# A change to a kernel

A Trainium2 kernel in raw Bass. Each change is traced through the code before it is run; then its result is given, and at the end why.

## The inputs

The reference program's inputs, by name, type and shape:

~~~text
x: float32 [32, 64, 512]
ctx_768: float32 [32, 512, 384]
mask_BxS2_bf1: bool [32, 512]
L0_xattn_Wq: float32 [512, 512]
L0_xattn_Wk: float32 [384, 512]
L0_xattn_Wv: float32 [384, 512]
L0_xattn_Wo: float32 [512, 512]
L0_attn_wq: float32 [512, 512]
L0_attn_wk: float32 [512, 512]
L0_attn_wv: float32 [512, 512]
L0_attn_wo: float32 [512, 512]
L0_ffn_w_router: float32 [512]
L0_ffn_W1: float32 [512, 2048]
L0_ffn_b1: float32 [2048]
L0_ffn_W2: float32 [2048, 512]
L0_ffn_b2: float32 [512]
~~~

## The kernel

This version passes the check below. Parts that the changes do not touch are left out, as marked.

~~~python
from contextlib import ExitStack
import numpy as np
import concourse.bass as bass
from concourse import mybir
F32 = mybir.dt.float32
F32R = mybir.dt.float32r
U8 = mybir.dt.uint8
ALU = mybir.AluOpType
ACT = mybir.ActivationFunctionType
AX_X = mybir.AxisListType.X
P = 128
HEADS = 16
BIG = 1.0e30
# ... lines 14 to 24 left out
def perceiver_layer(nc, x, ctxT, mask, wq, wk, wv, wo, aq, ak, av, ao, router, w1, b1, w2, b2,
                    cos_tab, sin_tab, causal, same_in, before_in, slot_in, out):
    B, SQ, D = x.shape
    _, C, SK = ctxT.shape
    HD = D // HEADS
    DT, CT, KT = D // P, C // P, SK // P
    G = B * SQ // P
    BPG = P // SQ
    CH = 4
    NCH = G // CH
    PAIRS = HEADS // 2
    SCALE = float(HD) ** -0.5
# ... lines 37 to 39 left out
    with stack:
        def sem(name):
            return stack.enter_context(nc.semaphore(name))
        s_stood = sem("stood")
        def settle(eng):
            eng.sem_inc(s_stood, 1)
        psum = stack.enter_context(nc.psum_tensor("psum", [P, 8, 512], F32))
        bank = [psum[:, i, :] for i in range(8)]
        def at_least(eng, sem, value):
            if not isinstance(value, int) or value > 0:
# ... lines 50 to 64 left out
        wo_h, wo_l = m("wo_h", [P, DT, D], F32R), m("wo_l", [P, DT, D], F32R)
# ... lines 66 to 80 left out
        s_tr, s_hi, s_lo, s_q, s_qe = sem("p1_tr"), sem("p1_hi"), sem("p1_lo"), sem("p1_q"), sem("p1_qe")
        s_wh, s_wl = sem("p1_wh"), sem("p1_wl")
        s_pw = sem("p1_pw")
        m = Map(nc, after_xw)
        xres = m("xres", [P, 1, D], F32)
        KK = m("KK", [P, PAIRS, SK], F32R)
        V_hl = m("V_hl", [P, 2, KT, PAIRS, 2, 2 * HD], F32R)
        prob = m("prob", [P, 2, SK], F32)
# ... lines 89 to 95 stand in the diff
        mask8 = m("mask8", [P, BPG, SK], U8)
        mbias = m("mbias", [P, BPG, SK], F32)
        ctx_at = m.at
        ctx_r = m("ctx_r", [P, CT, SK], F32)
# ... lines 100 to 106 stand in the diff
        s_xr = sem("p2_xres")
        s_z = sem("p2_zero")
        s_cx = sem("p2_cx")
        s_qz = sem("p2_qz")
        s_qd = [sem(f"p2_qd{i}") for i in range(2)]
# ... lines 112 to 120 stand in the diff
        AHEAD = 6
        TILES = KT + DT
        KV_ORDER = [(kind, t) for t in range(DT) for kind in "KV"]
        UPPER, LOWER = slice(0, P // 2), slice(P // 2, P)
        PRODUCTS = 3
        QUADS = SPT // 2
        def quad(m):
            return m % DT, m % QUADS // DT
# ... lines 129 to 134 left out
            kind, t = KV_ORDER[k % TILES]
            return V_hl[:, (k // TILES) % 2, t, :, 1, :] if kind == "V" else k_lo[:, t % 2, :]
        def kv_source(k):
            b = kv_bank(k)
            return b.rearrange("p (a n) -> p a n", a=PAIRS) if KV_ORDER[k % TILES][0] == "V" else b
        def moved(g, k):
# ... lines 141 to 148 stand in the diff
                pe.wait_ge(s_cx, g * (2 * BPG) + 2 * b + 2)
            if not (first and k < 2):
                pe.wait_ge(s_KVl, g * SPT + k - 1)
            for c in range(CT):
                if KV_ORDER[k % TILES][0] == "K":
                    parts = ((wk_h, ctx_h), (wk_l, ctx_h), (wk_h, ctx_l))
# ... lines 155 to 158 left out
                for i, (stat, mov) in enumerate(ops):
                    ins = pe.matmul(kv_bank(k)[:], stat, mov, start=(c == 0 and i == 0),
                                    stop=(c == CT - 1 and i == PRODUCTS - 1))
            ins.then_inc(s_KV, 1)
        def pe_slot(pe, g, j, first=False, last=False, tail=False):
            s = g * SPT + j
            b, p = j // PAIRS, j % PAIRS
            if not tail:
# ... lines 167 to 171 left out
                if not (first and j < 2):
                    pe.wait_ge(s_mx, s - 1)
                for q in (qz_h, qz_l):
                    ins = pe.matmul(S_bank[j % 2][:], q[:, p % 2, p // 2, :, :].rearrange("p a b -> p (a b)"),
                                    KK[:, p, :], start=(q is qz_h), stop=(q is qz_l))
                ins.then_inc(s_S, 1)
                if not (last and j + AHEAD >= SPT):
# ... lines 179 to 185 stand in the diff
                        ins = pe.matmul(Wo_bank[:], o[:, n, :, :].rearrange("p a b -> p (a b)"), w[:, n, :],
                                        start=(n == 0 and i == 0), stop=(n == DT - 1 and i == PRODUCTS - 1))
                ins.then_inc(s_Wo, 1)
            if not (first and j == 0) and not (tail and j > 0):
                pe.wait_ge(s_pn, s)
                if not (first and j <= 2):
                    pe.wait_ge(s_Tl, s - 2)
                for kt in range(KT):
                    ins = pe.transpose(T_bank[(j - 1) % 2][:, kt * P:(kt + 1) * P],
                                       prob[:, (j - 1) % 2, kt * P:(kt + 1) * P], ident[:])
                ins.then_inc(s_T, 1)
            if not (first and j < 3) and not (tail and j > 2):
                x = j - 3
                m = x // 2
                pe.wait_ge(s_Tl, s - 2)
# ... lines 201 to 207 stand in the diff
                for kt in range(KT):
                    ins = pe.matmul(PV_bank[m % 2][:, half],
                                    V_hl[:, x % SPT // PAIRS, kt, x % PAIRS, :, :].rearrange("p a b -> p (a b)"),
                                    PT[:, x % 4, kt, :, :].rearrange("p a b -> p (a b)"),
                                    start=(kt == 0), stop=(kt == KT - 1))
                ins.then_inc(s_PV, 1)
        def act_kv(act, g, k):
            act.wait_ge(s_KV, g * SPT + k + 1)
            if KV_ORDER[k % TILES][0] == "K" and not (isinstance(g, int) and g == 0 and k < 4):
                act.wait_ge(s_kk[k // 2 % 2], moved(g, k))
            act.activation(high_part(k), kv_source(k), ACT.Copy).then_inc(s_KVh, 1)
# ... lines 219 to 227 stand in the diff
                    act.wait_ge(s_PV, s - 5)
# ... lines 229 to 249 stand in the diff
            dve.bn_stats(st1[:], tok[:, bass.ds(g - 1, 1), :].rearrange("p a n -> p (a n)")).then_inc(s3_st, 1)
            dve.wait_ge(s3_st, g)
            settle(dve)
            dve.bn_aggr(mv1[:, 0, :], st1[:]).then_inc(s3_ag, 1)
            dve.wait_ge(s3_ag, g)
            dve.tensor_reduce(mv3[:, bass.ds(g - 1, 1), :].rearrange("p a n -> p (a n)"),
                              mv1[:].rearrange("p a n -> p n a"), AX_X, ALU.max).then_inc(s3_mv, 1)
        def layer_norm(dve, t):
            at_least(dve, s3_xn, t)
            dve.tensor_copy(cur[:, 0:2], mv3[:, bass.ds(t, 1), :].rearrange("p a b -> p (a b)"))
            dve.tensor_copy(cur[:, 2:3], rs3[:, bass.ds(t, 1)]).then_inc(s3_cu, 1)
            dve.wait_ge(s3_cu, t + 1)
            dve.tensor_scalar(xn3[:], tok[:, bass.ds(t, 1), :].rearrange("p a n -> p (a n)"), cur[:, 0:1],
                              cur[:, 2:3], ALU.subtract, ALU.mult).then_inc(s3_xn, 1)
# ... lines 264 to 269 stand in the diff
                    dve.wait_ge(s_T, s - 1)
                if j % PAIRS == 0:
# ... lines 272 to 315 stand in the diff
            n = g * BPG + b
            if not (first and b == 0):
                sp.wait_ge(s_cx, n * 2)
            settle(sp)
            sp.dma_start(ctx_r[:], ctxT[bass.ds(n, 1), :, :].rearrange("a (t p) n -> p (a t) n", p=P))\
                .then_inc(s_raw, 16)
            if not first:
                sp.wait_ge(s_mb, n - 1)
            settle(sp)
            sp.dma_start(mask8[:, b % BPG, :], mask[bass.ds(n, 1), :].broadcast_to([P, SK])).then_inc(s_mraw[b % BPG], 16)
        def sp_keys(sp, g, k):
            sp.wait_ge(s_KVl, g * SPT + k + 1)
            t = KV_ORDER[k % TILES][1]
            settle(sp)
            for rows, part, place in ((UPPER, k_hi, KK[UPPER, 2 * t, :]), (LOWER, k_hi, KK[LOWER, 2 * t + 1, :]),
                                      (UPPER, k_lo, KK[LOWER, 2 * t, :]), (LOWER, k_lo, KK[UPPER, 2 * t + 1, :])):
                sp.dma_start(place.bitcast(F32), part[rows, t % 2, :].bitcast(F32)).then_inc(s_kk[t % 2], 16)
        def sp_queries(sp, g, b, half):
            sp.wait_ge(s_qz, (g * BPG + b) * 16 + half * 8 + 4)
            t = slice(2 * half, 2 * half + 2)
            settle(sp)
            for pl, rows, other in ((0, UPPER, LOWER), (1, LOWER, UPPER)):
                sp.dma_start(qz_h[other, pl, t, :, :].rearrange("p a b c -> p (a b c)").bitcast(F32),
                             qz_h[rows, pl, t, :, :].rearrange("p a b c -> p (a b c)").bitcast(F32))\
                    .then_inc(s_qd[half], 16)
        def sp_tile(sp, g, first, last):
            if not last:
# ... lines 343 to 349 left out
            if not first:
                sp.wait_ge(s_x1, g + 1)
            settle(sp)
            sp.dma_start(xres[:], xt[:, bass.ds(g, 1), :]).then_inc(s_xr, 16)
            if not last:
# ... lines 355 to 357 left out
            if not last:
# ... lines 359 to 362 left out
        def pool_ctx(pool, g, b, first):
# ... lines 364 to 369 left out
            settle(pool)
            pool.tensor_scalar(ctx_h[:, b % 2, :, :], ctx_r[:], 1.0, None, ALU.mult).then_inc(s_cx, 1)
            pool.wait_ge(s_cx, n * 2 + 1)
            settle(pool)
            pool.tensor_tensor(ctx_l[:, b % 2, :, :], ctx_r[:], ctx_h[:, b % 2, :, :].bitcast(F32),
                               ALU.subtract).then_inc(s_cx, 1)
        def pool_q(pool, g, b, half, first, last):
            n = g * BPG + b
            if not (first and b == 0):
                pool.wait_ge(s_S, n * PAIRS - 4 + 4 * half)
            qt = tok[:, bass.ds(g, 1), :].rearrange("p a (n b q) -> p (a n) b q", n=DT, b=BPG)
            t = slice(2 * half, 2 * half + 2)
            for low in (0, 1):
                for r in range(4):
                    rows = slice(r * HD, (r + 1) * HD)
                    src, dst = qt[rows, t, b, :], qz_h[rows, r // 2, t, r % 2, :]
                    if low or r:
                        pool.wait_ge(s_qz, n * 16 + half * 8 + 4 * low + r)
                    elif half == 0:
                        pool.wait_ge(s_mb, n + 1)
                    elif not last or b < BPG - 1:
                        pool.wait_ge(s_cx, n * 2 + 4)
                    settle(pool)
                    if low:
                        ins = pool.tensor_tensor(qz_l[rows, r // 2, t, r % 2, :], src, dst.bitcast(F32), ALU.subtract)
# ... lines 395 to 397 left out
        def pool_mask(pool, g, b, first):
            n = g * BPG + b
            pool.wait_ge(s_mraw[b], g * 16 + 16)
            if not first:
                pool.wait_ge(s_mx, (n - 1) * PAIRS)
            if not (first and b == 0):
                pool.wait_ge(s_qz, n * 16)
            settle(pool)
# ... lines 406 to 416 stand in the diff
                if not (first and b == 0):
                    pool_mask(pool, g, b, first)
                    pool_q(pool, g, b, 0, first, last)
                if not first:
                    pool_outputs(pool, g, b * 2 - 3, (g * BPG + b) * 16 + 8)
                if not (last and b == BPG - 1):
                    pool_ctx(pool, g, b + 1, first)
                pool_q(pool, g, b, 1, first, last)
# ... lines 425 to 437 left out
        rope = m("rope", [P, 2, HD], F32)
        cmask = m("cmask", [P, SQ], F32)
# ... lines 440 to 451 left out
        with nc.Block() as block:
# ... lines 453 to 464 left out
            def _(pool):
# ... lines 466 to 472 left out
                def split(i, r, h, l):
                    pool.wait_ge(s_wkv[i], 16)
                    pool.tensor_scalar(h[:], r[:], 1.0, None, ALU.mult).then_inc(s_pw, 1)
                    pool.wait_ge(s_pw, 2 * i + 1)
                    pool.tensor_tensor(l[:], r[:], h[:].bitcast(F32), ALU.subtract).then_inc(s_pw, 1)
# ... lines 478 to 485 left out
                pool.wait_ge(s_qe, DT)
                pool_q(pool, 0, 0, 0, True, False)
            @block.vector
            def _(dve):
# ... lines 490 to 501 left out
                def normalize(c):
                    if c >= 1:
                        dve.wait_ge(s_tr, DT * c)
                    for t in range(CH):
                        dve.tensor_scalar(xn[:, t, :], tok[:, c * CH + t, :], mv[:, t, 0:1], rstd[:, t:t + 1],
                                          ALU.subtract, ALU.mult).then_inc(s_xn, 1)
                def low(c, k):
                    dve.wait_ge(s_hi, DT * c + k + 1)
                    dve.tensor_tensor(xnT_l[:, k, :], bank[k][:], xnT_h[:, k, :].bitcast(F32),
                                      ALU.subtract).then_inc(s_lo, 1)
                deviations(0)
                normalize(0)
                for k in range(DT):
                    dve.wait_ge(s_wh, k + 1)
                    dve.tensor_tensor(wq_l[:, k, :], wq_r[:, k, :], wq_h[:, k, :].bitcast(F32),
                                      ALU.subtract).then_inc(s_wl, 1)
                    low(0, k)
                deviations(1)
                normalize(1)
                for c in range(1, NCH):
                    low(c, 0)
                    low(c, 1)
# ... lines 524 to 526 left out
                    low(c, 2)
                    low(c, 3)
            @block.scalar
            def _(act):
# ... lines 531 to 533 left out
                def deviation(c):
                    act.wait_ge(s_var, CH * (c + 1))
                    act.activation(rstd[:], mv[:, :, 1], ACT.Sqrt, bias=epsb[:]).then_inc(s_sd, 1)
                def high(c, k):
# ... lines 538 to 540 left out
                    act.activation(xnT_h[:, k, :], bank[k][:], ACT.Copy).then_inc(s_hi, 1)
                deviation(0)
                for k in range(DT):
                    act.wait_ge(s_w[k], 16)
                    act.activation(wq_h[:, k, :], wq_r[:, k, :], ACT.Copy).then_inc(s_wh, 1)
                for k in range(DT):
                    high(0, k)
                deviation(1)
                for c in range(NCH):
                    if c + 1 < NCH:
                        high(c + 1, 0)
                        high(c + 1, 1)
                    if c + 2 < NCH:
                        deviation(c + 2)
                    act.wait_ge(s_q, DT * (c + 1))
# ... lines 556 to 562 stand in the diff
                act.wait_ge(s_qe, DT * NCH)
            @block.tensor
            def _(pe):
                def transpose(c, k):
                    pe.wait_ge(s_xn, CH * (c + 1))
                    if c >= 1:
                        pe.wait_ge(s_lo, DT * (c - 1) + k + 1)
                    for t in range(CH):
                        ins = pe.transpose(bank[k][:, t * P:(t + 1) * P], xn[:, t, k * P:(k + 1) * P], ident[:])
# ... lines 572 to 575 left out
                for c in range(NCH):
                    for k in range(DT):
# ... lines 578 to 580 left out
                        for mt in range(DT):
                            if c >= 1 and k == 0:
                                pe.wait_ge(s_qe, DT * (c - 1) + mt + 1)
                            for w, y in ((wq_h, xnT_h), (wq_h, xnT_l), (wq_l, xnT_h)):
                                ins = pe.matmul(bank[4 + mt][:], w[:, k, mt * P:(mt + 1) * P], y[:, k, :],
# ... lines 586 to 595 left out
        with nc.Block() as block:
            @block.sync
            def _(sp):
                for k in range(0, AHEAD, 2):
                    sp_keys(sp, 0, k)
                tiles(sp, lambda g, first, last: sp_tile(sp, g, first, last))
                sp.wait_ge(s_KV, B * TILES)
                for i, w in enumerate((aq, ak, av)):
                    sp.dma_start(raw3[:, i], w.rearrange("(t p) n -> p t n", p=P)).then_inc(s3_w[i], 16)
                for i in range(BPG):
                    rows = slice(i * SQ, (i + 1) * SQ)
                    sp.dma_start(rope[rows, 0, :], cos_tab).then_inc(s3_c, 16)
                    sp.dma_start(rope[rows, 1, :], sin_tab).then_inc(s3_c, 16)
                    sp.dma_start(cmask[rows, :], causal).then_inc(s3_c, 16)
            @block.gpsimd
            def _(pool):
                tiles(pool, lambda g, first, last: pool_tile(pool, g, first, last))
# ... lines 613 to 617 left out
                pool.tensor_scalar(qw_h[:], raw3[:, 0], 1.0, None, ALU.mult).then_inc(s3_ws, 1)
                pool.wait_ge(s3_ws, 1)
                pool.tensor_tensor(qw_l[:], raw3[:, 0], qw_h[:].bitcast(F32), ALU.subtract).then_inc(s3_ws, 1)
                pool.wait_ge(s3_w[1], 16)
                pool.wait_ge(s3_ws, 2)
                pool.tensor_scalar(kw_h[:], raw3[:, 1], 1.0, None, ALU.mult).then_inc(s3_ws, 1)
            @block.tensor
            def _(pe):
                def tile(g, first, last):
                    for j in range(SPT):
                        pe_slot(pe, g, j, first, last)
                for k in range(2, AHEAD):
                    pe_kv(pe, 0, k, True)
                tiles(pe, tile)
                for j in (0, 1, 2, 6):
                    pe_slot(pe, G, j, tail=True)
            @block.scalar
            def _(act):
                def tile(g, first, last):
                    for j in range(SPT):
                        act_slot(act, g, j, first, last)
# ... lines 639 to 645 stand in the diff
            @block.vector
            def _(dve):
                def tile(g, first, last):
                    for j in range(SPT):
                        dve_slot(dve, g, j, first, last)
                dve.sem_inc(s_x1, 1)
                for k in range(AHEAD):
                    dve_kv(dve, 0, k)
                tiles(dve, tile)
                for j in (0, 1, 2, 3, 7):
                    if j == 7:
# ... lines 657 to 659 left out
                        dve.wait_ge(s_PV, G * SPT)
                        layer_norm(dve, 0)
                    dve_slot(dve, G, j, tail=True)
        KEEP = SQ // 2
# ... lines 664 to 669 left out
        same, before = m("same", [P, P], F32), m("before", [P, P], F32)
# ... lines 671 to 681 left out
        qb = m("qb", [P, DT, BPG, 4, SQ], F32)
        pb_h = m("pb_h", [P, DT, BPG, 2, P], F32R)
        sm = m("sm", [P, 2, DT, 2, BPG, SQ], F32)
# ... lines 685 to 718 left out
        def pe3(pe, t, par):
# ... lines 720 to 730 left out
            if has(t + 1):
# ... lines 732 to 735 left out
                project(pe, bank[2], x3_h[:, nxt, :, :], x3_l[:, nxt, :, :], qw_h, qw_l).then_inc(s3_Q, 1)
# ... lines 737 to 751 left out
            if has(t + 1):
# ... lines 753 to 756 left out
                project(pe, bank[3], x3_h[:, nxt, :, :], x3_l[:, nxt, :, :], kw_h, kw_l).then_inc(s3_K, 1)
# ... lines 758 to 765 left out
            if has(t + 1):
# ... lines 767 to 770 left out
                project(pe, bank[2], x3_h[:, nxt, :, :], x3_l[:, nxt, :, :], vw_h, vw_l).then_inc(s3_V, 1)
# ... lines 772 to 815 left out
        def p_block(h, b):
            rows, heads = slice(b * SQ, (b + 1) * SQ), slice(2 * h, 2 * h + 2)
            return (bank[h][rows, :].rearrange("p (n l c) -> p n l c", n=2, l=2),
                    pb_h[rows, heads, b, :, :], pb_l[rows, heads, b, :, :])
        def act3(act, t, par):
            nxt = 1 - par
            copy = lambda o, i: act.activation(o, i, ACT.Copy)
            if has(t):
# ... lines 824 to 828 left out
                copy(k_T[:].rearrange("p n c -> p (n c)"), bank[1]).then_inc(s3_kT, 1)
            if has(t - 1):
                at_least(act, s3_PV, 2 * t - 2)
                for h in range(2):
                    act.wait_ge(s3_PT, 2 * t - 1 + h)
                    for b in range(BPG):
                        src, high, _ = p_block(h, b)
                        copy(high, src).then_inc(s3_pa, 1)
            if has(t):
                act.wait_ge(s3_su, t + 1)
                s_ = sm[:, par].rearrange("p a b c d -> p (a b c d)")
                act.activation(s_, s_, ACT.Exp).then_inc(s3_ex, 1)
            if has(t - 1):
                at_least(act, s3_Wo, t - 1)
                for pair in range(2):
                    act.wait_ge(s3_PV, 2 * t - 1 + pair)
                    for r in range(4):
                        src, high, _ = o_block(pair, r)
                        copy(high, src).then_inc(s3_oa, 1)
            if has(t + 2):
                act.wait_ge(s3_XT, t + 3)
                at_least(act, s3_V, t + 1)
                copy(x3_h[:, par].rearrange("p n c -> p (n c)"), bank[0]).then_inc(s3_xh, 1)
            if has(t + 1):
# ... lines 853 to 857 left out
                copy(v_h[:, nxt, :], bank[2]).then_inc(s3_vh, 1)
        def rotate_parts(dve, psum_bank, done, pool_sem, pool_count):
            at_least(dve, pool_sem, pool_count)
            p4 = psum_bank.rearrange("p (h i) -> p h i", h=HEADS)
            dve.tensor_tensor(r_cos[:].rearrange("p (h i) -> p h i", h=HEADS), p4,
                              rope[:, 0:1, :].broadcast_to([P, HEADS, HD]), ALU.mult).then_inc(done, 1)
# ... lines 864 to 878 left out
        def act_deviations(act, tiles):
            act.wait_ge(s4_mv, tiles.stop)
            act.activation(rs3[:, tiles], mv3[:, tiles, 1], ACT.Sqrt, bias=epsb[:]).then_inc(s4_sd, 1)
        def dve_deviations(dve, tiles, done):
# ... lines 883 to 885 left out
            dve.scalar_tensor_tensor(out=nmr[:, tiles], in0=mv3[:, tiles, 0], scalar=-1.0, in1=rs3[:, tiles],
                                     op0=ALU.mult, op1=ALU.mult).then_inc(s4_nm, 1)
        MOST, REST = slice(0, G - CH), slice(G - CH, G)
        def dve3(dve, t, par):
# ... lines 890 to 895 left out
            if has(t):
                at_least(dve, s3_PT, 2 * t - 2)
                for n in range(DT):
                    dve.wait_ge(s3_S, 4 * t + n + 1)
                    src = bank[4 + n % 2].rearrange("p (u w) -> p u w", w=P)[:, :, 0:SQ]
                    dve.scalar_tensor_tensor(out=sm[:, par, n].rearrange("p l b k -> p (l b) k"), in0=src,
                                             scalar=SCALE, in1=cmask[:].rearrange("p (a k) -> p a k", a=1)
                                             .broadcast_to([P, 4, SQ]), op0=ALU.mult, op1=ALU.add).then_inc(s3_ms, 1)
# ... lines 904 to 914 left out
            if has(t - 1):
                at_least(dve, s3_PV, 2 * t - 2)
                for h in range(2):
                    for b in range(BPG):
                        src, high, low = p_block(h, b)
                        dve.wait_ge(s3_pa, 4 * (t - 1) + 2 * h + b + 1)
                        dve.tensor_tensor(low, src, high.bitcast(F32), ALU.subtract).then_inc(s3_pd, 1)
            if has(t - 1):
                at_least(dve, s3_Wo, t - 1)
                for pair in range(2):
                    for r in range(4):
                        src, high, low = o_block(pair, r)
                        dve.wait_ge(s3_oa, 8 * (t - 1) + 4 * pair + r + 1)
                        dve.tensor_tensor(low, src, high.bitcast(F32), ALU.subtract).then_inc(s3_od, 1)
            if has(t + 2):
                dve.wait_ge(s3_xh, t + 3)
                dve.tensor_tensor(x3_l[:, par].rearrange("p n c -> p (n c)"), bank[0],
                                  x3_h[:, par].rearrange("p n c -> p (n c)").bitcast(F32),
                                  ALU.subtract).then_inc(s3_xl, 1)
            if has(t + 1):
                dve.wait_ge(s3_vh, t + 2)
                dve.tensor_tensor(v_l[:, nxt, :], bank[2], v_h[:, nxt, :].bitcast(F32), ALU.subtract).then_inc(s3_v, 1)
            if has(t):
                dve.wait_ge(s3_ex, t + 1)
                dve.tensor_reduce(rc3[:, 0, :], sm[:, par].rearrange("p n l b k -> p (n l b) k"), AX_X,
                                  ALU.add).then_inc(s3_sm, 1)
# ... lines 941 to 943 left out
            if isinstance(t, int) and t == 0:
                dve.wait_ge(s3_z, 3)
                dve.wait_ge(s3_wa, 2)
                dve.tensor_tensor(ow_l[:], ow_r[:], ow_h[:].bitcast(F32), ALU.subtract).then_inc(s3_wd, 1)
            if isinstance(t, int) and t == G:
                dve_deviations(dve, MOST, 0)
            if has(t - 1):
                dve.wait_ge(s3_Wo, t)
                dve.tensor_tensor(one_tile(t - 1), bank[3], one_tile(t - 1), ALU.add).then_inc(s3_x, 1)
        def pool3(pool, t, par):
            if has(t + 1):
# ... lines 955 to 957 left out
                pool.tensor_tensor(q_r[:], r_cos[:], r_sin[:], ALU.add).then_inc(s3_aq, 1)
            if has(t):
# ... lines 960 to 962 left out
                pool.tensor_tensor(s_, s_, mx3[:].rearrange("p (u a) -> p u a", a=1).broadcast_to([P, HEADS, SQ]),
                                   ALU.subtract).then_inc(s3_su, 1)
            if has(t + 1):
# ... lines 966 to 968 left out
                pool.tensor_tensor(k_r[:], r_cos[:], r_sin[:], ALU.add).then_inc(s3_ak, 1)
            if has(t):
# ... lines 971 to 973 left out
                pool.tensor_tensor(s_, s_, rc3[:, 1, :].rearrange("p (u a) -> p u a", a=1)
                                   .broadcast_to([P, HEADS, SQ]), ALU.mult).then_inc(s3_pn, 1)
# ... lines 976 to 983 left out
        with nc.Block() as block:
# ... lines 985 to 1003 left out
            def _(dve):
                def low(weights, h, l):
                    dve.tensor_tensor(l[:], raw3[:, weights], h[:].bitcast(F32), ALU.subtract).then_inc(s3_wd, 1)
# ... lines 1007 to 1018 left out
            def _(act):
                act3(act, -2, 0)
                act.wait_ge(s3_w[2], 16)
                act.activation(vw_h[:], raw3[:, 2], ACT.Copy).then_inc(s3_wa, 1)
                act.wait_ge(s3_mv, G)
                act.activation(rs3[:, G - 1:G], mv3[:, G - 1, 1:2], ACT.Sqrt, bias=epsb[:]).then_inc(s3_sd, 1)
# ... lines 1025 to 1065 left out
        def split_high(act, n, e):
            act.wait_ge(s5_w[e], 32 * (n // DEEP + 1) if isinstance(n, int) else (n - e) * (32 // DEEP) + 32)
            at_least(act, s5_Y, n - DEEP + 1)
            act.activation(w_h[:, e], w_r[:, e], ACT.Copy).then_inc(s5_wh, 1)
        def split_low(pool, n, e):
            pool.wait_ge(s5_wh, n + 1)
            settle(pool)
            pool.tensor_tensor(w_l[:, e], w_r[:, e], w_h[:, e].bitcast(F32), ALU.subtract).then_inc(s5_wl, 1)
# ... lines 1074 to 1086 left out
        with nc.Block() as block:
# ... lines 1088 to 1100 left out
            def _(pool):
                def add(c):
                    pool.wait_ge(s4_xn, CH * c + CH)
                    t = tok[:, c * CH:(c + 1) * CH, :]
                    pool.tensor_tensor(t, t, xn4[:, c % XN], ALU.add).then_inc(s4_tk, 1)
# ... lines 1106 to 1111 left out
            def _(dve):
                def scores(c):
                    for t in range(CH):
                        dve.wait_ge(s4_xn, CH * c + t + 1)
                        n = CH * c + t
                        dve.tensor_tensor_reduce(dots[:, t, :], xn4[:, c % XN, t, :], router_sb[:], 1.0, 0.0,
                                                 ALU.mult, ALU.add, s_all[:, n:n + 1]).then_inc(s4_s, 1)
# ... lines 1119 to 1121 left out
                    dve.tensor_tensor(dg[:, c % 2], ident[:].rearrange("p (a n) -> p a n", a=1).broadcast_to([P, CH, P]),
                                      s_all[:, c * CH:(c + 1) * CH].rearrange("p (t a) -> p t a", a=1)
                                      .broadcast_to([P, CH, P]), ALU.mult).then_inc(s4_dg, 1)
                def compare(c):
                    dve.wait_ge(s4_R, c + 1)
                    for t in range(CH):
                        row, own = bank4(c, 0)[:, t * P:(t + 1) * P], s_all[:, c * CH + t:c * CH + t + 1]
                        dve.scalar_tensor_tensor(out=junk[:, 2 * t, :], in0=row, scalar=own, in1=same[:],
                                                 op0=ALU.is_gt, op1=ALU.mult, accum_out=r1[:, t:t + 1]).then_inc(s4_eq, 1)
                        dve.scalar_tensor_tensor(out=junk[:, 2 * t + 1, :], in0=row, scalar=own, in1=before[:],
                                                 op0=ALU.is_equal, op1=ALU.mult, accum_out=r2[:, t:t + 1]).then_inc(s4_eq, 1)
                def one_hot(c):
                    dve.wait_ge(s4_eq, 2 * CH * (c + 1))
                    dve.tensor_tensor(rank[:], r1[:], r2[:], ALU.add).then_inc(s4_rk, 1)
# ... lines 1136 to 1141 left out
                def low(c, h):
                    dve.wait_ge(s4_gh, 2 * c + h + 1)
                    at = slice((2 * c + h) * P, (2 * c + h + 1) * P)
                    dve.tensor_tensor(xs_l[:, :, at], bank4(c, 1 + h).rearrange("p (k n) -> p k n", k=DT),
                                      xs_h[:, :, at].bitcast(F32), ALU.subtract).then_inc(s4_gl, 1)
# ... lines 1147 to 1164 left out
                def split(f, n, e, q):
# ... lines 1166 to 1170 left out
                    dve.tensor_tensor(hid_l[:, e, :], hid[:, e, :], hid_h[:, e, :].bitcast(F32),
                                      ALU.subtract).then_inc(s5_gl, 1)
                    if isinstance(n, int) and n in between:
                        between[n]()
                def update(q):
                    dve.wait_ge(s5_Y, FF * (q + 1))
                    at_least(dve, s5_Sc, TPC * q)
                    for i in range(4):
                        dve.tensor_tensor(y_sb[:, i, :], y_bank[i], b2_sb[:], ALU.add).then_inc(s5_y, 1)
# ... lines 1180 to 1182 left out
                    for t in range(TPC * q, TPC * (q + 1)):
                        dve.wait_ge(s5_Sc, t + 1)
                        dve.scalar_tensor_tensor(out=tok[:, t, :], in0=sc_bank[t % 2], scalar=w_all[:, t:t + 1],
                                                 in1=tok[:, t, :], op0=ALU.mult, op1=ALU.add).then_inc(s5_x, 1)
                ffn_tiles(dve, split, update)
            @block.scalar
            def _(act):
                def normalize(c):
# ... lines 1191 to 1194 left out
                    for t in range(CH):
                        n = CH * c + t
                        act.activation(xn4[:, c % XN, t, :], tok[:, n, :], ACT.Identity, bias=nmr[:, n:n + 1],
                                       scale=rs3[:, n:n + 1]).then_inc(s4_xn, 1)
                def high(c, h):
                    act.wait_ge(s4_G, 2 * c + h + 1)
                    at = slice((2 * c + h) * P, (2 * c + h + 1) * P)
                    act.activation(xs_h[:, :, at], bank4(c, 1 + h).rearrange("p (k n) -> p k n", k=DT),
                                   ACT.Copy).then_inc(s4_gh, 1)
                def one_hots(c):
                    act.wait_ge(s4_T, c + 1)
                    act.activation(ohT[:, c * CH:(c + 1) * CH, :], bank4(c, 3).rearrange("p (k n) -> p k n", k=CH),
                                   ACT.Copy).then_inc(s4_oc, 1)
# ... lines 1208 to 1225 left out
                def gelu(f, n, e, q):
# ... lines 1227 to 1230 left out
                    act.activation(hid[:, e % 2, :], h_bank[e % 2], ACT.Gelu_apprx_tanh,
                                   bias=b1_sb[:, bass.ds(f, 1)]).then_inc(s5_g, 1)
# ... lines 1233 to 1236 left out
            def _(pe):
# ... lines 1238 to 1271 left out
                def hidden(n, e, q):
                    pe.wait_ge(s5_wl, n + 1)
                    at_least(pe, s5_g, n - 1)
                    for k in range(DT):
                        cols = slice(q * 4 * P, (q + 1) * 4 * P)
# ... lines 1277 to 1357 left out
~~~

## The check

Each version is built for the chip and then run in the instruction-level simulator with its race detector on. The run must end, and the outputs must be finite and agree with the reference within bounds. A version can fail by a data race, a semaphore race, a deadlock, NaN or inf, wrong values, a read of memory that it has not written, or a refusal by the build. The simulator fills memory that was never written with NaN and refuses most reads of bytes that still belong to an earlier tile. The race detector takes semaphore waits and drains, with what follows from them, as order. Queue order serves between TensorE's matmuls and transposes, except in the row-tile case below; on another engine it does not order a compute instruction's write after an earlier compute instruction's read, whatever the distance. It also counts as data races, when nothing orders them, two engines on one PSUM bank and 32-partition quadrant, reads included; two matmuls from different row tiles of one tiling mode into one bank and quadrant; and two Pool instructions in which different Q7 cores both read or both write the same 16 partitions, the cores being counted from each operand's start partition. A wait on an engine's compute instruction covers its earlier compute instructions. Most reads of SBUF or PSUM bytes last written under another tensor's name are refused, padding included.

## Change 1, to the kernel above

~~~diff
--- before.py
+++ after.py
@@ -89,7 +89,7 @@
         PT = m("PT", [P, 4, KT, 2, P], F32R)
         PT_end = m.at
         OT_h, OT_l = m("OT_h", [P, DT, BPG, SQ], F32R), m("OT_l", [P, DT, BPG, SQ], F32R)
-        mx, nmx = m("mx", [P, 4], F32), m("nmx", [P, 4], F32)
+        nmx = m("nmx", [P, 4], F32)
         rsum, rinv = m("rsum", [P, 4], F32), m("rinv", [P, 4], F32)
         assert m.at >= end1, (m.at, end1)
         qz_h, qz_l = m("qz_h", [P, 2, DT, 2, SQ], F32R), m("qz_l", [P, 2, DT, 2, SQ], F32R)
@@ -100,7 +100,7 @@
         ctx_h, ctx_l = m("ctx_h", [P, 2, CT, SK], F32R), m("ctx_l", [P, 2, CT, SK], F32R)
         ctx_end = m.at
         k_hi, k_lo = m("k_hi", [P, 2, SK], F32R), m("k_lo", [P, 2, SK], F32R)
-        o_main, o_sum = m("o_main", [P // 2, 2, P], F32), m("o_sum", [P, 2, 2, SQ], F32)
+        o_main, o_low = m("o_main", [P, 2, 2, SQ], F32), m("o_low", [P, 2, 2, SQ], F32)
         assert m.at <= nc.sbuf_usable_end, m.at
         s_raw = sem("p2_ctx")
         s_mraw = [sem(f"p2_mask{i}") for i in range(BPG)]
@@ -112,9 +112,9 @@
         s_kk = [sem(f"p2_kk{i}") for i in range(2)]
         s_mb = sem("p2_mb")
         s_S, s_KV, s_T, s_PV, s_Wo = sem("p2_S"), sem("p2_KV"), sem("p2_T"), sem("p2_PV"), sem("p2_Wo")
-        s_mx, s_nm, s_ex, s_ri, s_pn = sem("p2_mx"), sem("p2_nm"), sem("p2_ex"), sem("p2_ri"), sem("p2_pn")
+        s_mx, s_ex, s_ri, s_pn = sem("p2_mx"), sem("p2_ex"), sem("p2_ri"), sem("p2_pn")
         s_Th, s_Tl, s_KVh, s_KVl = sem("p2_Th"), sem("p2_Tl"), sem("p2_KVh"), sem("p2_KVl")
-        s_Oa, s_Of, s_Oh, s_Ol = sem("p2_Oa"), sem("p2_Of"), sem("p2_Oh"), sem("p2_Ol")
+        s_Om, s_Oc, s_Oh, s_Or, s_Ol = sem("p2_Om"), sem("p2_Oc"), sem("p2_Oh"), sem("p2_Or"), sem("p2_Ol")
         s_x1 = sem("p2_x1")
         S_bank, KV_bank, T_bank, PV_bank, Wo_bank = bank[0:2], bank[2:4], bank[4:6], bank[6:8], bank[6]
         SPT = BPG * PAIRS
@@ -141,8 +141,13 @@
             return (g * BPG + k // TILES) * (64 * DT // 2) + k % TILES // 4 * 64
         def pt_half(j, low):
             return PT[:, j % 4, :, 1 if low else 0, :]
-        def pv_part(m, rows):
-            return PV_bank[m % 2][rows, :].rearrange("p (a l n) -> p a l n", a=2, l=2)
+        def own_part(x, h, low):
+            rows = slice((P // 2 if low else 0) + h * HD, (P // 2 if low else 0) + (h + 1) * HD)
+            half = PV_bank[x // 2 % 2][rows, x % 2 * 2 * P:(x % 2 + 1) * 2 * P]
+            return half.rearrange("p (l h n) -> p l h n", l=2, h=2)[:, :, h, :]
+        def own_place(x, h):
+            rows = slice(x % 2 * 2 * HD + h * HD, x % 2 * 2 * HD + (h + 1) * HD)
+            return rows, x // 4 % 2, x // 2 % 2
         def pe_kv(pe, g, k, first):
             b, t = k // TILES, KV_ORDER[k % TILES][1]
             if k % TILES == 0:
@@ -179,7 +184,9 @@
                     pe_kv(pe, g, j + AHEAD, first)
             if j == 6 and not first:
                 pe.wait_ge(s_Ol, g * DT)
-                pe.wait_ge(s_Of, g * (4 * QUADS) + (0 if tail else 4))
+                if not tail:
+                    pe.wait_ge(s_Om, g * (2 * SPT) + 4)
+                    pe.wait_ge(s_Oc, g * (2 * SPT) + 4)
                 pe.wait_ge(s_x1, g)
                 for n in range(DT):
                     for i, (o, w) in enumerate(((OT_h, wo_h), (OT_l, wo_h), (OT_h, wo_l))):
@@ -201,7 +208,8 @@
                 if x % PAIRS == 0:
                     pe.wait_ge(s_KVl, g * SPT + x + TILES)
                 if x % 2 == 0 and not (first and m < 2):
-                    pe.wait_ge(s_Of, g * (4 * QUADS) + 4 * (m - 1))
+                    pe.wait_ge(s_Om, g * (2 * SPT) + 4 * (m - 1))
+                    pe.wait_ge(s_Oc, g * (2 * SPT) + 4 * (m - 1))
                 if x == 4 and not first:
                     pe.wait_ge(s_x1, g + 1)
                 half = slice(x % 2 * 2 * P, (x % 2 + 1) * 2 * P)
@@ -219,9 +227,14 @@
         def dve_kv(dve, g, k):
             dve.wait_ge(s_KVh, g * SPT + k + 1)
             dve.tensor_tensor(low_part(k), kv_source(k), high_part(k).bitcast(F32), ALU.subtract).then_inc(s_KVl, 1)
+        def outputs_of(j, first, tail):
+            return not (first and j < 4) and not (tail and j > 3)
         def act_slot(act, g, j, first=False, last=False, tail=False):
             s = g * SPT + j
             c = slice(j % 4, j % 4 + 1)
+            x = j - 4
+            if not tail and not (last and j - 1 + AHEAD >= SPT) and not (first and j == 0):
+                act_kv(act, g, j - 1 + AHEAD)
             if not (first and j < 2) and not (tail and j > 1):
                 act.wait_ge(s_T, s - 1)
                 if not (first and j < 6):
@@ -229,21 +242,26 @@
                 act.activation(pt_half(j - 2, False), T_bank[j % 2].rearrange("p (k n) -> p k n", k=KT),
                                ACT.Copy).then_inc(s_Th, 1)
             if not tail:
-                act.wait_ge(s_nm, s + 1)
-                act.activation(prob[:, j % 2, :], prob[:, j % 2, :], ACT.Exp, bias=nmx[:, c], scale=SCALE,
+                act.wait_ge(s_mx, s + 1)
+                act.activation(prob[:, j % 2, :], prob[:, j % 2, :], ACT.Exp, bias=nmx[:, c], scale=-1.0,
                                accum_out=rsum[:, c]).then_inc(s_ex, 1)
-            if not tail and not (last and j - 1 + AHEAD >= SPT) and not (first and j == 0):
-                act_kv(act, g, j - 1 + AHEAD)
+            if outputs_of(j, first, tail):
+                act.wait_ge(s_PV, s - 3)
+                if x % 4 == 0 and not (first and x < 8):
+                    act.wait_ge(s_Ol, g * DT + x // 4 - 1)
+                for h in range(2):
+                    rows, i, q = own_place(x, h)
+                    act.activation(o_low[rows, i, q, :], own_part(x, h, True)[:, 0, :], ACT.Copy).then_inc(s_Oc, 1)
+            if not tail:
+                act.wait_ge(s_ri, s + 1)
+                act.activation(prob[:, j % 2, :], prob[:, j % 2, :], ACT.Copy, scale=rinv[:, c]).then_inc(s_pn, 1)
             if j % 4 == 0 and not (first and j < 8):
                 m = (j - 6) // 2
                 n, odd = quad(m)
-                act.wait_ge(s_Of, g * (4 * QUADS) + 4 * m + 4)
+                act.wait_ge(s_Om, g * (2 * SPT) + 2 * (j - 4))
                 if m == 1 and not first:
                     act.wait_ge(s_Wo, g)
-                act.activation(OT_h[:, n - 1:n + 1, odd, :], o_sum[:, m // 2 % 2, :, :], ACT.Copy).then_inc(s_Oh, 1)
-            if not tail:
-                act.wait_ge(s_ri, s + 1)
-                act.activation(prob[:, j % 2, :], prob[:, j % 2, :], ACT.Copy, scale=rinv[:, c]).then_inc(s_pn, 1)
+                act.activation(OT_h[:, n - 1:n + 1, odd, :], o_main[:, m // 2 % 2, :, :], ACT.Copy).then_inc(s_Oh, 1)
         def dve_stats(dve, g):
             dve.wait_ge(s_x1, g + 1)
             settle(dve)
@@ -264,6 +282,7 @@
         def dve_slot(dve, g, j, first=False, last=False, tail=False):
             s = g * SPT + j
             c = slice(j % 4, j % 4 + 1)
+            x = j - 4
             if not tail:
                 dve.wait_ge(s_S, s + 1)
                 if not (first and j < 2):
@@ -272,44 +291,30 @@
                     dve.wait_ge(s_mb, g * BPG + j // PAIRS + 1)
                 settle(dve)
                 dve.tensor_tensor_reduce(prob[:, j % 2, :], S_bank[j % 2][:], mbias[:, j // PAIRS, :], 1.0,
-                                         -3.0e38, ALU.add, ALU.max, mx[:, c]).then_inc(s_mx, 1)
-                dve.wait_ge(s_mx, s + 1)
-                dve.tensor_scalar(nmx[:, c], mx[:, c], -SCALE, None, ALU.mult).then_inc(s_nm, 1)
+                                         3.0e38, ALU.subtract, ALU.min, nmx[:, c]).then_inc(s_mx, 1)
+                if not (last and j - 1 + AHEAD >= SPT) and not (first and j == 0):
+                    dve_kv(dve, g, j - 1 + AHEAD)
             if j == 7 and not first:
                 dve.wait_ge(s_Wo, g)
                 dve.wait_ge(s_xr, g * 16)
                 dve.tensor_tensor(tok[:, bass.ds(g - 1, 1), :], Wo_bank[:].rearrange("p (a n) -> p a n", a=1),
                                   xres[:], ALU.add).then_inc(s_x1, 1)
-            m = (j - 5) // 2
-            outputs = j % 2 == 1 and not (first and j < 5) and not (tail and j > 3)
-            quads = g * QUADS + m
-            if outputs:
-                dve.wait_ge(s_PV, g * SPT + 2 * m + 2)
-                if not (first and m == 0):
-                    dve.wait_ge(s_Of, g * (4 * QUADS) + 4 * m)
-                dve.tensor_reduce(o_main[:], pv_part(m, UPPER).rearrange("p a l n -> p a n l"), AX_X,
-                                  ALU.add).then_inc(s_Oa, 1)
             if not (first and j < 2) and not (tail and j > 1):
                 dve.wait_ge(s_Th, s - 1)
                 dve.tensor_tensor(pt_half(j - 2, True), T_bank[j % 2].rearrange("p (k n) -> p k n", k=KT),
                                   pt_half(j - 2, False).bitcast(F32), ALU.subtract).then_inc(s_Tl, 1)
-            if outputs:
-                dve.wait_ge(s_Oa, quads + 1)
-                if m % 2 == 0 and not (first and m < 4):
-                    dve.wait_ge(s_Ol, (g * QUADS + m) // 2 - 1 if isinstance(g, int) else g * DT + (m // 2 - 1))
-                for a in range(2):
-                    for h in range(2):
-                        rows, cols = slice(h * HD, (h + 1) * HD), slice(h * SQ, (h + 1) * SQ)
-                        low = slice(P // 2 + h * HD, P // 2 + (h + 1) * HD)
-                        place = slice(a * 2 * HD + h * HD, a * 2 * HD + (h + 1) * HD)
-                        dve.tensor_tensor(o_sum[place, m // 2 % 2, m % 2, :], pv_part(m, low)[:, a, 0, cols],
-                                          o_main[rows, a, cols], ALU.add).then_inc(s_Of, 1)
+            if outputs_of(j, first, tail):
+                dve.wait_ge(s_PV, s - 3)
+                if x % 4 == 0 and not (first and x < 8):
+                    dve.wait_ge(s_Ol, g * DT + x // 4 - 1)
+                for h in range(2):
+                    rows, i, q = own_place(x, h)
+                    dve.tensor_reduce(o_main[rows, i, q, :], own_part(x, h, False).rearrange("p l n -> p n l"), AX_X,
+                                      ALU.add).then_inc(s_Om, 1)
             if tail:
                 return
             dve.wait_ge(s_ex, s + 1)
             dve.reciprocal(rinv[:, c], rsum[:, c]).then_inc(s_ri, 1)
-            if not (last and j - 1 + AHEAD >= SPT) and not (first and j == 0):
-                dve_kv(dve, g, j - 1 + AHEAD)
             if j == 11 and not first:
                 dve_stats(dve, g)
         def sp_context(sp, g, b, first):
@@ -406,11 +411,16 @@
             pool.tensor_scalar(mbias[:, b, :], mask8[:, b, :], -1.0, BIG, ALU.add, ALU.mult).then_inc(s_mb, 1)
         def pool_outputs(pool, g, i, queries):
             n, odd = quad(2 * i + 1)
+            high = OT_h[:, n - 1:n + 1, odd, :].bitcast(F32)
             pool.wait_ge(s_Oh, g * DT + i + 1)
             pool.wait_ge(s_qz, queries)
             settle(pool)
-            pool.tensor_tensor(OT_l[:, n - 1:n + 1, odd, :], o_sum[:, i % 2, :, :],
-                               OT_h[:, n - 1:n + 1, odd, :].bitcast(F32), ALU.subtract).then_inc(s_Ol, 1)
+            pool.tensor_tensor(o_main[:, i % 2, :, :], o_main[:, i % 2, :, :], high, ALU.subtract).then_inc(s_Or, 1)
+            pool.wait_ge(s_Or, g * DT + i + 1)
+            pool.wait_ge(s_Oc, g * (2 * SPT) + 8 * i + 8)
+            settle(pool)
+            pool.tensor_tensor(OT_l[:, n - 1:n + 1, odd, :], o_main[:, i % 2, :, :], o_low[:, i % 2, :, :],
+                               ALU.add).then_inc(s_Ol, 1)
             pool.wait_ge(s_Ol, g * DT + i + 1)
         def pool_tile(pool, g, first=False, last=False):
             for b in range(BPG):
@@ -556,7 +566,8 @@
                     for mt in range(DT):
                         act.activation(
                             tok[:, c * CH:(c + 1) * CH, mt * P:(mt + 1) * P],
-                            bank[4 + mt][:].rearrange("p (t n) -> p t n", t=CH), ACT.Copy).then_inc(s_qe, 1)
+                            bank[4 + mt][:].rearrange("p (t n) -> p t n", t=CH), ACT.Copy,
+                            scale=-SCALE).then_inc(s_qe, 1)
                     if c + 1 < NCH:
                         high(c + 1, 2)
                         high(c + 1, 3)
@@ -639,7 +650,7 @@
                 for k in range(AHEAD):
                     act_kv(act, 0, k)
                 tiles(act, tile)
-                for j in (0, 1, 4):
+                for j in (0, 1, 2, 3, 4):
                     act_slot(act, G, j, tail=True)
                 act.wait_ge(s3_mv, G - 1)
                 act.activation(rs3[:, 0:G - 1], mv3[:, 0:G - 1, 1], ACT.Sqrt, bias=epsb[:]).then_inc(s3_sd, 1)
~~~

### Trace

1. The diff, hunk by hunk.
 - `mx` goes, so `nmx` starts earlier.
 - `o_main` becomes `[P, 2, 2, SQ]`. `o_low` takes the shape of `o_sum`.
 - `s_nm`, `s_Oa`, `s_Of` go. `s_Om`, `s_Oc`, `s_Or` come.
 - `own_part` and `own_place` replace `pv_part`, addressing banks 6 and 7 per slot x.
 - PE: the `s_Of` waits at j == 6 and at even x become waits on `s_Om` and `s_Oc`.
 - ACT: `act_kv` moves to the front, Exp uses scale -1.0, copies of the low part into `o_low` are added, and the `OT_h` copy moves last and reads `o_main`.
 - DVE: the reduce takes subtract/min into `nmx`, `dve_kv` moves up, and outputs are done per slot.
 - Pool: `o_main -= OT_h`, then `+ o_low` gives `OT_l`.
 - Phase 1 scales q by `-SCALE`. The ACT tail runs j = 0..4.

2. Sizes. Four DT blocks and the 512-column banks give D = 512, HD = 32. BPG = 2 gives SQ = 64, PAIRS = 8, SPT = 16, QUADS = 8, SK = 512, KT = 4. `o_main` was 2·128·4 = 1024 bytes per partition and is now 2·2·64·4 = 1024. `o_low` equals `o_sum`. Does `assert m.at >= end1` still hold with `mx` gone? `end1` is in lines left out, so the total cannot be formed. This stays a small doubt.

3. Softmax sign. S is now -SCALE·qk. `ALU.subtract` with `mbias` gives -(SCALE·qk + mbias), and min with initial 3.0e38 gives minus the maximum in `nmx`. Exp with scale -1.0 and that bias is exp(value - max). A masked key has -BIG in `mbias`, prob = +1e30, and exp gives 0. The numbers agree.

4. Stale operand? ACT reads `nmx` after `act.wait_ge(s_mx, s + 1)`, and the DVE reduce that writes it carries that increment. The dropped `s_nm` is replaced by the same instruction's completion.

5. Places. For x = 5: `own_place` gives rows 64+32h, i = 1, q = 0; the old code had a = 1, m = 2, m//2%2 = 1, m%2 = 0, the same place. For x = -1 in a later tile: rows 64+32h, i = 1, q = 1, as x = 15 gives. `own_part` takes columns `(l h n)` of the 256-column half. The upper rows are summed over l, and the low rows use l = 0 only, as before. Starts are at 0/32/64/96 with 32 partitions, in F32. ScalarE and VectorE may both read PSUM.

6. ACT against DVE on a PV bank: DVE reads rows h·32, quadrants 0 and 1, while ACT reads rows 64+h·32, quadrants 2 and 3. Those are disjoint quadrants, so this pairing does not collide.

7. PE against readers when a bank is reused. For x = 4, m = 2, slot 7, PE waits for `s_Om` and `s_Oc` ≥ 4(m-1) = 4. Each slot adds two to each, so 4 covers x = 0 and 1, the last users of bank 6. Good for even x.

8. Now odd x. Does PE wait for the reads of x-1, which lie in the same bank? The guard is `if x % 2 == 0 and not (first and m < 2)`, so odd x has no `s_Om` or `s_Oc` wait. The old reader waited `s_PV >= g * SPT + 2 * m + 2`, for both halves. The new one waits `dve.wait_ge(s_PV, s - 3)`, for x alone.

9. First trip, g = 0, j = 4. PE slot 3 wrote x = 0 into `PV_bank[0]` = bank 6, columns 0..255, and `s_PV` became 1. DVE slot 4 waits `s_PV` ≥ 1 and reduces bank 6 rows 0..31, then rows 32..63. PE slot 4 has x = 1, m = 0, half = columns 256..511 of bank 6. The stationary is `(a b)` of 2 by 64, so it writes all 128 partitions, every quadrant.

10. Can another wait order the two? PE slot 4 before its PV matmuls:
 - `s_mx` ≥ 3: DVE slot 2.
 - `pe_kv` k = 10: `s_KVl` ≥ 9. `dve_kv` of k = 8 is in DVE slot 3.
 - transposes: `s_pn` ≥ 4, ACT slot 3.
 - `s_Tl` ≥ 2: `pt_half(1, True)`, in DVE slot 3.
 None reaches DVE slot 4. The left-out lines 167 to 171 sit before the S matmul of this same slot. DVE slot 4 cannot pass its own `s_S` ≥ 5 until that matmul is done, so no wait there could be on the slot-4 reads without stopping everything.

11. The other direction: is the read after x = 1's write? DVE slot 4 waits `s_S` ≥ 5, `s_KVh` for k = 9, `s_Th` ≥ 3 and `s_PV` ≥ 1. The S matmul precedes the PV matmuls in PE slot 4. `s_Th` ≥ 3 leads to `s_T` ≥ 3, PE slot 3. `s_PV` reaches 2 only with x = 1. Nothing waits for 2 here.

12. So PE writes bank 6 in quadrants 0 and 1 while VectorE may read them. The columns differ, but the Trainium skill's PSUM page says to guard by bank and quadrant, and that disjoint columns still collide. ACT slot 4 has the same wait `s_PV` ≥ 1 and copies rows 64..127 of bank 6, so it meets the same write in quadrants 2 and 3.

13. Middle trip: j = 6 has x = 2 read in bank 7 while PE slot 6 writes x = 3 in bank 7. Every even j repeats this. At odd j the reader is at odd x in one bank and PE at the next even x in the other, which is clean. The last tile is alike.

14. Remaining places. Deadlock: ACT's early `act_kv` of k = j+5 waits for PE slot j-1, whose kv stands before its transposes, so no cycle appears. The `OT_h` copy at j = 8 waits `s_Om` ≥ 8, reached in DVE slot 7. Reuse of `o_main` and `o_low` waits `s_Ol` ≥ x//4 - 1, the block of equal parity; Pool's `s_Ol` increment follows both its reads. Pool's second step waits `s_Or` and `s_Oc` ≥ 8i+8, which cover x = 4i..4i+3. The j == 6 `Wo_bank` write waits for the x = 0 and 1 reads.

15. Weighing. The allocation assert is only a doubt. The unordered access of PE slot 4 against DVE and ACT slot 4 on bank 6 is present at the first output and rests on printed waits. The arithmetic looks right, so the expected first failure is a PSUM bank conflict reported as a data race.

Verdict before the run: it fails with a data race (chance of passing: 4 in 100).

### Result

The version was refused by the build.

~~~text
AssertionError: tensor_tensor_reduce: (op0=subtract, op1=min) has no custom-DVE op; supported combos are [('add', 'add'), ('add', 'max'), ('add', 'min'), ('mult', 'add'), ('mult', 'max'), ('subtract', 'max')]
  line 665, in _: tiles(dve, tile)
  line 438, in tiles: tile(0, True, False)
  line 661, in tile: dve_slot(dve, g, j, first, last)
  line 293, in dve_slot: dve.tensor_tensor_reduce(prob[:, j % 2, :], S_bank[j % 2][:], mbias[:, j // PAIRS, :], 1.0,
~~~

## Trying a fix

The message refuses `tensor_tensor_reduce` with `op0=subtract, op1=min`, at line 293 in `dve_slot`, reached through lines 661, 438 and 665 while the first tile is built. The change's `3.0e38, ALU.subtract, ALU.min` set it off. The listed pair `('add', 'min')` gives the same negated maximum if `mbias` holds +BIG at masked keys: -SCALE·qk + BIG. So `pool_mask` must multiply by `-BIG`; keeping max would lose the direct `nmx`. The build stopped before the fault of trace steps 8 to 13 could show: at even j both readers wait only for `s_PV` of x, while PE slot j writes x + 1 into that bank. They need count s - 2 there; PE slot j needs only slot j - 1's results, so waiting in the readers is the smallest cure.

~~~diff
--- before.py
+++ after.py
@@ -247,5 +247,5 @@
                                accum_out=rsum[:, c]).then_inc(s_ex, 1)
             if outputs_of(j, first, tail):
-                act.wait_ge(s_PV, s - 3)
+                act.wait_ge(s_PV, s - (2 + j % 2))
                 if x % 4 == 0 and not (first and x < 8):
                     act.wait_ge(s_Ol, g * DT + x // 4 - 1)
@@ -292,5 +292,5 @@
                 settle(dve)
                 dve.tensor_tensor_reduce(prob[:, j % 2, :], S_bank[j % 2][:], mbias[:, j // PAIRS, :], 1.0,
-                                         3.0e38, ALU.subtract, ALU.min, nmx[:, c]).then_inc(s_mx, 1)
+                                         3.0e38, ALU.add, ALU.min, nmx[:, c]).then_inc(s_mx, 1)
                 if not (last and j - 1 + AHEAD >= SPT) and not (first and j == 0):
                     dve_kv(dve, g, j - 1 + AHEAD)
@@ -305,5 +305,5 @@
                                   pt_half(j - 2, False).bitcast(F32), ALU.subtract).then_inc(s_Tl, 1)
             if outputs_of(j, first, tail):
-                dve.wait_ge(s_PV, s - 3)
+                dve.wait_ge(s_PV, s - (2 + j % 2))
                 if x % 4 == 0 and not (first and x < 8):
                     dve.wait_ge(s_Ol, g * DT + x // 4 - 1)
@@ -409,5 +409,5 @@
                 pool.wait_ge(s_qz, n * 16)
             settle(pool)
-            pool.tensor_scalar(mbias[:, b, :], mask8[:, b, :], -1.0, BIG, ALU.add, ALU.mult).then_inc(s_mb, 1)
+            pool.tensor_scalar(mbias[:, b, :], mask8[:, b, :], -1.0, -BIG, ALU.add, ALU.mult).then_inc(s_mb, 1)
         def pool_outputs(pool, g, i, queries):
             n, odd = quad(2 * i + 1)
~~~

The pair is on the printed list, and Exp with scale -1.0 still yields exp(value - max), with 0 at masked keys. At even j both readers now follow both halves of the bank; at odd j PE writes the other bank. The tail's largest count, G * SPT at j = 2, is reached by PE's tail slot 2. PE slot j waits for nothing that readers do in slot j, so no cycle appears. Left-out Pool and PE lines remain a moderate risk. Chance of passing: 82 in 100.

The patched version passed the check.

The pass confirms the supported pair; the longer `s_PV` wait, tested only with it, is not proven alone. Nothing ran on a chip. The patch cures both faults for the check and keeps the change's aim. It gives up reading an even x while PE writes x + 1. "PE slot j needs only slot j - 1's results" is too narrow: slot 6 also waits for Pool's `s_Ol`. "PE slot j waits for nothing that readers do in slot j" is false at j = 7 of a later tile: with x == 4, PE waits `s_x1` for g + 1, which DVE's slot 7 supplies. No cycle follows, because DVE raises `s_x1` there before its wait on `s_PV`, and at odd j that wait asks only for PE slot 6's result.

## Why change 1 failed

The deciding rule comes from the message: this instruction is built only for the listed pairs of operations. The lines were safe before because `ALU.add, ALU.max` is listed.

The build stopped before the race detector, so the bank conflict has its own rule, from the check and the Trainium skill's page "PSUM — Partial Sum Buffer". TensorE and a reader must be ordered per bank and 32-partition quadrant, even over disjoint columns. Before the change, the DVE reader waited `s_PV` for `2 * m + 2`, both halves of the bank, so PE could not still be writing the second half. Reading each x by itself dropped that.

On a chip. The build refuses this version, so no program exists and nothing reaches a chip.

The trace in hindsight. Step 3 stopped short. It took `ALU.subtract` with `ALU.min` and proved the arithmetic, which is right, but never asked whether `tensor_tensor_reduce` exists for that pair. Step 4 returned to the same instruction only for its semaphore. The diff showed `ALU.add, ALU.max` becoming a new pair on a fused instruction; that should have been a legality question, ranked ahead of any race, since the build meets it first.

Step 2's doubt about `assert m.at >= end1` is closed by the run: the build got past allocation to `dve_slot`.

No run showed the race of steps 8 to 13 by itself, but its counts hold on recounting, and no printed wait orders the accesses. The patched version mends it together with the refusal, so its pass does not show what the operation pair alone would have given. Steps 9 to 13 were sound; step 15 and the verdict were wrong to name the second fault as the first failure.

To carry over. When a change gives a fused instruction such as `tensor_tensor_reduce` a new pair of operations, check that this exact pair is supported before checking its arithmetic or ordering, since the build meets that first.
